# A change to a kernel

A Trainium2 kernel in raw Bass. Each change is traced through the code before it is run; then its result is given, and at the end why.

## The inputs

The reference program's inputs, by name, type and shape:

~~~text
L0_attn_x: float32 [4, 1024, 128]
L0_attn_wq: float32 [128, 32]
L0_attn_bq: float32 [32]
L0_attn_wqc: float32 [32, 0]
L0_attn_bqc: float32 [0]
L0_attn_wqr: float32 [128, 128]
L0_attn_bqr: float32 [128]
L0_attn_wkv: float32 [128, 32]
L0_attn_bkv: float32 [32]
L0_attn_wkr: float32 [128, 128]
L0_attn_bkr: float32 [128]
L0_attn_wkc: float32 [32, 0]
L0_attn_bkc: float32 [0]
L0_attn_wv: float32 [32, 128]
L0_attn_bv: float32 [128]
L0_attn_wo: float32 [128, 128]
L0_attn_bo: float32 [128]
L0_ffn_ln_scale: float32 [128]
L0_ffn_ln_bias: float32 [128]
L0_ffn_gate_w: float32 [8, 128]
L0_ffn_Wg: float32 [8, 128, 256]
L0_ffn_Wu: float32 [8, 128, 256]
L0_ffn_Wd: float32 [8, 256, 128]
L0_ffn_sWg: float32 [128, 256]
L0_ffn_sWu: float32 [128, 256]
L0_ffn_sWd: float32 [256, 128]
~~~

## The kernel

This version passes the check below. Parts that the changes do not touch are left out, as marked.

~~~python
from contextlib import ExitStack
import numpy as np
import concourse.bass as bass
from concourse import mybir
F32 = mybir.dt.float32
F32R = mybir.dt.float32r
BF16 = mybir.dt.bfloat16
I32 = mybir.dt.int32
ALU = mybir.AluOpType
ACT = mybir.ActivationFunctionType
AX_X = mybir.AxisListType.X
P = 128
B, S, E = 4, 1024, 128
H, HD = 16, 8
DC = 32
NE, INTER = 8, 256
# ... lines 17 to 19 left out
CT = 512
NT = CT // P
CHUNKS = B * S // CT
PAIRS = CHUNKS // 2
# ... lines 24 to 32 left out
DMA = 16
TOKENS = B * S
PICKS = 2 * TOKENS
REGION = TOKENS + P
TILES = PICKS // P + NE
SPARE = NE * REGION
SLOTS = SPARE + NE * P
XW = P + 2
COL_W, COL_ID = P, P + 1
PAIR_T = 2 * NT
T_RANK, T_BASE, T_EDGE, T_UPTO, T_TILE, T_DUMP = 0, 64, 128, 160, 224, 296
TAB_N = 368
def exists(i, n):
    return not isinstance(i, int) or 0 <= i < n
def wait(eng, sem, value):
    if not isinstance(value, int) or value > 0:
        eng.wait_ge(sem, value)
# ... lines 50 to 53 left out
def at_row(a, b):
    if isinstance(b, int):
        return a[b]
    dims = " ".join(f"d{i}" for i in range(1, len(a.shape)))
# ... lines 58 to 63 left out
STEPS = [
# ... lines 65 to 75 left out
NS = len(STEPS)
# ... lines 77 to 105 left out
    slots, at = [[] for _ in range(GH * NS)], 0
    for i, item in enumerate(seq):
        at = max(at, i * (GH * NS - 1) // max(N_ITEMS, len(seq)))
# ... lines 109 to 113 left out
FIRST_T = 40
FIRST_P = FIRST_T // 2
NP = TILES // 2
LATE_T = TILES - FIRST_T
SIDE = {"base": (0, 24), "turn": (0, 32), "project": (1, 0), "xf": (2, 36), "logits0": (3, 4), "logits1": (3, 8), "ranks": (3, 28), "count": (3, 30)}
LAST_SIDE = {"logits0": (3, 0), "logits1": (3, 2), "ranks": (3, 13), "count": (3, 15)}
# ... lines 120 to 123 left out
def side_items(g, slot):
    q = side_pair(g)
    places = {**SIDE, **LAST_SIDE} if q == PAIRS - 2 else SIDE
    return [(kind, q) for kind, at in places.items()
            if q >= 0 and at == (g % NG, slot) and (kind != "base" or q == 0) and (kind != "count" or q == PAIRS - 2)]
def units():
    seq = []
    for c in range(CHUNKS):
        if c in (4, 5):
            seq += [("tile", 2 * (c - 4) + i, 0) for i in range(2)]
        if c == CHUNKS - 2:
            seq += [("tile", q, 0) for q in range(4, NP)]
# ... lines 136 to 141 stand in the diff
    order, n = [], 0
    for g in range(-1, G):
        for slot, items in enumerate(wide_items(g)):
            for kind, off, which in items:
                order.append((g, slot, kind, g + off, which, n))
                n += 1
            for kind, q in side_items(g, slot):
                order.append((g, slot, kind, q, 0, None))
    order.append((G, 0, "out", G - 1, 1, n))
# ... lines 151 to 154 left out
def block_kernel(nc, x_d, wq_d, wqs_d, bq_d, wk_d, wks_d, bk_d, wkv_d, bkv_d, wv_d, bv_d, wo_d, bo_d,
# ... lines 156 to 160 left out
    xm_d = nc.dram_tensor("x_mid", (CHUNKS, P, NT, E), F32, kind="Internal").ap()
    xf_d = nc.dram_tensor("xf_turned", (CHUNKS, P, CT), F32, kind="Internal").ap()
    y_d = nc.dram_tensor("expert_rows", (PICKS + TILES * P, P), F32, kind="Internal").ap()
    x_v = x_d.rearrange("b (h t p) e -> b h p t e", h=2, p=P)
    out_v = out_d.rearrange("b (h t p) e -> b h p t e", h=2, p=P)
    with ExitStack() as top:
        ps = top.enter_context(nc.psum_tensor("ps", [P, 8, CT], F32))
# ... lines 168 to 170 left out
        def sem(stack, name):
            return stack.enter_context(nc.semaphore(name))
# ... lines 173 to 179 left out
        tab = sb(top, "tab", [P, TAB_N])
# ... lines 181 to 252 left out
        with ExitStack() as one:
# ... lines 254 to 270 left out
            full = sb(one, "full", [P, 2, 2, CT])
            rest = sb(one, "rest", [P, 2, 2, CT])
            parts = sb(one, "parts", [P, 2, 2, 3, CT], BF16)
# ... lines 274 to 297 left out
            B_XT, B_C, B_V = 0, 5, 6
            block = one.enter_context(nc.Block())
            @block.sync
            def _(sp):
# ... lines 302 to 306 left out
                def store(j, p):
                    c = 2 * j + p
                    at = slice(p * CT, (p + 1) * CT)
                    sp.wait_ge(v_ok, c + 1)
                    qb, kb, vb = at_row(qd, j), at_row(kd, j), at_row(vd, j)
                    sp.dma_start(vb[:, NT * p:NT * p + NT, :], v_st[:, p]).then_inc(stored[p], DMA)
                    sp.wait_ge(low_ok, 2 * c + 2)
                    for i in range(3):
                        for which, dst in enumerate((qb, kb)):
                            sp.dma_start(dst[:, i, :, at], parts[:, p, which, i]).then_inc(stored[p], DMA)
# ... lines 317 to 424 left out
            def _(dve):
                def stats(j, p):
# ... lines 427 to 509 left out
        xs_early = sb(top, "rows", [P, 2, 2, NT, XW])
# ... lines 511 to 514 left out
        st = sb(top, "stats", [P, 2, 2, NT, 6])
# ... lines 516 to 518 left out
        nb = sb(top, "shift", [P, 2, CHUNKS, NT])
# ... lines 520 to 526 left out
        earlier = sb(top, "earlier", [P, P], BF16)
# ... lines 528 to 537 left out
        pos = sb(top, "places", [P, PAIRS, 2, PAIR_T], I32)
# ... lines 539 to 618 left out
        def normalize(act, k, c, src, out, ts):
# ... lines 620 to 623 left out
            for t in ts:
                last = act.activation(out[:, t], src[:, t], ACT.Identity, scale=rstd[:, k, c, t:t + 1],
                                      bias=nb[:, k, c, t:t + 1])
# ... lines 627 to 659 left out
        def stats(dve, k, c, src):
# ... lines 661 to 676 left out
        def shift(dve, k, c):
# ... lines 678 to 822 left out
        with ExitStack() as two:
# ... lines 824 to 840 left out
            oT_ok = sem(two, "oT_ok")
# ... lines 842 to 844 left out
            TILE_RING = 9
            BATCH = 8
            q_words = q_space[:].rearrange("p r h s -> p (r h s)").bitcast(F32)
            k_words = k_space[:].rearrange("p r h s -> p (r h s)").bitcast(F32)
            x_mid = q_words[:, 0:CHUNKS * CT].rearrange("p (c t e) -> p c t e", c=CHUNKS, e=E)
            shared = sb(two, "shared", [P, CHUNKS, NT, E])
            gs, hu, hT = (k_words[:, at:at + 2 * CT].rearrange("p (i n) -> p i n", i=2) for at in (0, 2 * CT, 10 * CT))
            xf_in = k_words[:, 4 * CT:10 * CT].rearrange("p (c n) -> p c n", n=CT)
            yn, yo = (k_words[:, (4 + 2 * i) * CT:(6 + 2 * i) * CT].rearrange("p (r t e) -> p r t e", r=2, e=E) for i in range(2))
# ... lines 854 to 860 stand in the diff
            st2 = sb(two, "out_stats", [P, CHUNKS, NT, 6])
            mv2 = sb(two, "out_mean_var", [P, CHUNKS, NT, 2])
            ve2 = sb(two, "out_var_eps", [P, CHUNKS, NT])
            rstd2 = sb(two, "out_rstd", [P, CHUNKS, NT])
            nb2 = sb(two, "out_shift", [P, CHUNKS, NT])
            over = sb(two, "over", [1, NE, TOKENS // P])
            n_tiles = sb(two, "n_tiles", [1, 3, NE])
            upto = sb(two, "upto", [1, NE, NE])
# ... lines 869 to 874 stand in the diff
            t_hi = sb(two, "tile_hi", [P, 2, 2 * P], F32R)
            t_lo = sb(two, "tile_lo", [P, 2, 2 * P], F32R)
            dump = sb(two, "dump_rows", [P, TILE_RING, 2])
            to = sb(two, "tile_to", [P, TILE_RING, 2], I32)
            x_hi_ok = sem(two, "x_hi_ok")
            x_lo_ok = sem(two, "x_lo_ok")
            xf_back = [sem(two, f"xf_back{i}") for i in range(2)]
            mid_back = sem(two, "mid_back")
            ln2 = sem(two, "ln2")
            rstd2_ok = sem(two, "rstd2_ok")
            normed2 = sem(two, "normed2")
            sh_gate = sem(two, "sh_gate")
            sh_up = sem(two, "sh_up")
            sh_silu = sem(two, "sh_silu")
            sh_hu = sem(two, "sh_hu")
            sh_down = sem(two, "sh_down")
# ... lines 891 to 896 stand in the diff
            xt_in = [sem(two, f"xt_in{r}") for r in range(TILE_RING)]
            xt_turned = sem(two, "xt_turned")
            t_hi_ok = sem(two, "t_hi_ok")
# ... lines 900 to 903 left out
            h_turned = sem(two, "h_turned")
            hT_ok = sem(two, "hT_ok")
            y_made = sem(two, "y_made")
# ... lines 907 to 909 left out
            y_sent = [sem(two, f"y_sent{r}") for r in range(TILE_RING)]
            y_got = [sem(two, f"y_got{k}_{c}") for k in range(2) for c in range(CHUNKS)]
            z_ok = sem(two, "z_ok")
            yo_ok = sem(two, "yo_ok")
            y_out = [sem(two, f"y_out{p}") for p in range(2)]
            B_XT, B_ONE, B_Y, B_HT = 0, 1, 6, 7
            B_ROWS, B_PROJ = (B_Y, B_HT), (B_ONE, B_XT)
            MORE_AT = 2 * PAIR_T * NE
            LAST = PAIRS - 1
            A, Z = CHUNKS - 2, CHUNKS - 1
            block = two.enter_context(nc.Block())
            def of_group(g):
                return [(p, *e) for p, e in enumerate(WIDE) if e[0] == g]
# ... lines 923 to 932 stand in the diff
            def slot_bank(u):
                return 2 + 2 * (u % 2)
            def gated_by(eng, u):
                kind, n, i = UNITS[u]
                if kind == "tile":
                    eng.wait_ge(h_ok, n + 1)
                else:
                    eng.wait_ge(sh_hu, 2 * n + i + 1)
            def read_by(eng, u):
                kind, n, _ = UNITS[u]
                if kind == "tile":
                    eng.wait_ge(h_turned, n + 1)
                else:
                    eng.wait_ge(sh_down, n + 1)
            def kept_before(eng, u):
                for kind, n, i in reversed(UNITS[:u]):
                    if kind == "tile":
                        return eng.wait_ge(y_kept, 2 * n + 2)
                    if i == 1:
                        return eng.wait_ge(sh_kept, n + 1)
            def tile_before(u):
                return u > 0 and UNITS[u - 1][0] == "tile" and u - 1 != LAST_TILE
            @block.sync
            def _(sp):
                def load(g):
                    wait(sp, pv_done, NS * (g - RING + 1))
# ... lines 959 to 988 left out
                for g in range(G):
                    if g + 2 < G:
                        load(g + 2)
                    items = of_group(g)
# ... lines 993 to 1001 left out
                for i in range(2):
                    rows = slice(P * i, P * (i + 1))
# ... lines 1004 to 1013 left out
                sp.dma_start(xs_d[SPARE:].rearrange("(n p) w -> p n w", p=P),
                             empty[:].unsqueeze(1).to_broadcast([P, NE, XW])).then_inc(padded, DMA)
                regs = [sp.alloc_register(f"row{i}") for i in range(FIRST_T)]
                PADS_AT, HALF = 13, LATE_T // 2
                def load_tile(q, lo):
                    r = q % TILE_RING
                    if q >= TILE_RING:
                        sp.wait_ge(y_sent[r], y_sent_until(r, q - TILE_RING))
# ... lines 1022 to 1029 left out
                for q in range(TILE_RING):
                    load_tile(q, 0)
                for c in (A, Z):
                    store_mid(sp, c)
                for c in (A, Z):
                    copy_rows(sp, c)
                for q in range(TILE_RING, PADS_AT):
                    load_tile(q, 0)
                sp.wait_ge(pad_ok, 1)
                sp.load(regs[0:NE], pad_at[0:1, 0:NE])
# ... lines 1040 to 1046 stand in the diff
                sp.wait_ge(padded, DMA * (NE + 1))
                sp.wait_ge(sent, scattered(PAIRS))
                for q in range(FIRST_P, NP):
                    if 2 * (q - FIRST_P) == HALF:
                        sp.load(regs[HALF:LATE_T], row_at[0:1, FIRST_T + HALF:])
# ... lines 1052 to 1063 stand in the diff
            @block.gpsimd
            def _(pool):
                def split_neg(g):
# ... lines 1067 to 1069 left out
                    nc.gpsimd.tensor_scalar(n[0], m, -1.0, None, ALU.mult).then_inc(split, 1)
                    pool.wait_ge(split, 5 * g + 1)
                    nc.gpsimd.tensor_tensor(left[:], m, n[0], ALU.add).then_inc(split, 1)
                    pool.wait_ge(split, 5 * g + 2)
                    nc.gpsimd.tensor_scalar(n[1], left[:], -1.0, None, ALU.mult).then_inc(split, 1)
                    pool.wait_ge(split, 5 * g + 3)
                    nc.gpsimd.tensor_tensor(left[:], left[:], n[1], ALU.add).then_inc(split, 1)
                    pool.wait_ge(split, 5 * g + 4)
                    nc.gpsimd.tensor_scalar(n[2], left[:], -1.0, None, ALU.mult).then_inc(split, 1)
# ... lines 1079 to 1115 left out
                def out_root(c):
                    pool.wait_ge(ln2, 4 * c + 3)
                    nc.gpsimd.tensor_tensor(rstd2[:, c], ve2[:, c], neghalf[:], ALU.pow).then_inc(rstd2_ok, 1)
                def send_rows(q):
# ... lines 1120 to 1122 left out
                    for i in range(2):
                        nc.gpsimd.indirect_dma_start(
                            out=y_d, out_offset=bass.IndirectOffsetOnAxis(ap=to[:, r, i:i + 1], axis=0),
                            in_=yt[:, r, i], in_offset=None).then_inc(y_sent[r], DMA)
                rows_sent(LAST - 1, 12, 4)
                for k in range(2):
                    for c in (A, Z):
# ... lines 1130 to 1132 left out
                first, each_time = 4, 3
                for q in range(NP):
                    send_rows(q)
# ... lines 1136 to 1142 stand in the diff
                def keep_out(g, half):
                    act.wait_ge(pv_done, NS * g + (HALF0, NS)[half])
                    if g > 0:
                        act.wait_ge(wide_used, used_after("out", g - 1, half))
                    act.activation(oT[:, half], ps[:, B_O], ACT.Copy).then_inc(oT_ok, 1)
                def rows_of(c):
                    return xf_in[:, c] if c < A else xfT[:, c % 2]
                def x_high(c):
                    if c < A:
# ... lines 1152 to 1154 left out
                    wait(act, sh_up, 2 * (c - 1))
                    act.activation(x_hi[:, c % 2], rows_of(c), ACT.Copy).then_inc(x_hi_ok, 1)
# ... lines 1157 to 1192 left out
                def keep_shared(c):
                    act.wait_ge(sh_down, c + 1)
                    act.activation(shared[:, c].rearrange("p t e -> p (t e)"), ps[:, B_Y], ACT.Copy).then_inc(sh_kept, 1)
                def norm_proj(c):
                    normalize(act, 0, c, ps[:, B_PROJ[c % 2]].rearrange("p (t e) -> p t e", e=E), at_rows(c), range(NT))
                def keep_hi(q):
                    act.wait_ge(xt_turned, q + 1)
                    wait(act, gu_ok, 2 * (q - 1))
                    act.activation(t_hi[:, q % 2], ps[:, B_XT, 0:2 * P], ACT.Copy).then_inc(t_hi_ok, 1)
# ... lines 1202 to 1206 left out
                def keep_y(q):
                    act.wait_ge(y_made, q + 1)
                    if q >= TILE_RING:
                        act.wait_ge(y_sent[q % TILE_RING], y_sent_until(q % TILE_RING, q - TILE_RING))
                    for i in range(2):
                        act.activation(yt[:, q % TILE_RING, i], ps[:, B_Y, P * i:P * (i + 1)], ACT.Copy,
                                       scale=xt[:, q % TILE_RING, i, COL_W:COL_W + 1]).then_inc(y_kept, 1)
                def chain(u):
                    if u == 2:
                        norm_proj(A)
                    if u == 3:
                        norm_proj(Z)
                    if u == 5:
                        norm_rows(act, A, range(NT))
                    if u == 6:
                        norm_rows(act, Z, range(NT))
                    if u == 7:
                        keep_xf(act, A, B_ONE)
                    if u == 8:
# ... lines 1226 to 1235 stand in the diff
                    else:
                        silu(u, n, i)
                        if i == 0 and n + 1 < CHUNKS:
# ... lines 1239 to 1242 left out
                        keep_hi(u - BEFORE_TILES + 1)
                    if tile_before(u):
                        keep_y(UNITS[u - 1][1])
# ... lines 1246 to 1261 stand in the diff
                def join(g, n):
                    base = JOIN * g
                    b = bm[:, g % 2]
                    def slots(at, *dims):
                        return bass.AP(b.tensor, b.offset + at, [*b.ap[:2], *dims])
                    dve.wait_ge(wide_used, n + 1)
                    v.reduce_max(fours[:], slots(FULL_AT, (4, 4), (1, 4)), AX_X).then_inc(joined, 1)
                    to = slots(1, (TOP_AT - 1, 2), (1, 3))
                    v.tensor_tensor(to, to, slots(28, (3, 2), (4, 3)), ALU.max).then_inc(joined, 1)
                    dve.wait_ge(joined, base + 2)
                    to = slots(2, (TOP_AT - 2, 2), (1, 2))
                    v.tensor_tensor(to, to, slots(33, (-3, 2), (4, 2)), ALU.max).then_inc(joined, 1)
                    dve.wait_ge(joined, base + 3)
                    to = slots(3, (TOP_AT - 3, 2))
                    v.tensor_tensor(to, to, slots(38, (-9, 2)), ALU.max).then_inc(joined, 1)
                    dve.wait_ge(joined, base + 4)
                    v.tensor_tensor(slots(4, (1, 4)), slots(TOP_AT + 3, (-1, 4)), fours[:], ALU.max).then_inc(joined, 1)
                def first_tiles(bank):
                    by_e = [1, FIRST_T, NE]
                    full = S * (PAIRS - 1) // P
                    number = tab[0:1, T_TILE:T_TILE + FIRST_T]
                    edge = tab[0:1, T_EDGE + 1:T_EDGE + 1 + full]
# ... lines 1284 to 1291 stand in the diff
                    dve.wait_ge(first_table, 3)
                    v.reduce_sum(n_tiles[:, 1], upto[:], AX_X).then_inc(first_table, 1)
                    v.memset(used[:, 2, NE:NE + 1], 0.0).then_inc(first_table, 1)
                    dve.wait_ge(first_table, 4)
                    v.tensor_tensor(le[:, 0], n_tiles[:, 1].unsqueeze(1).to_broadcast(by_e),
                                    number.unsqueeze(2).to_broadcast(by_e), ALU.is_le).then_inc(first_table, 1)
                    v.tensor_scalar(used[:, 0, 0:NE], n_tiles[:, 1], float(FIRST_T), None, ALU.min).then_inc(first_table, 1)
                    v.tensor_tensor(used[:, 1, 0:NE], n_tiles[:, 1], n_tiles[:, 0], ALU.subtract).then_inc(first_table, 1)
                    dve.wait_ge(first_table, 6)
                    v.reduce_sum(tl[:, 0], le[:, 0], AX_X).then_inc(first_table, 1)
                    v.tensor_tensor(le[:, 1], le[:, 0], n_tiles[:, 0].unsqueeze(1).to_broadcast(by_e), ALU.mult).then_inc(first_table, 1)
                    dve.wait_ge(first_table, 9)
                    v.tensor_scalar(w_at[:, 0:FIRST_T], tl[:, 0], float(NE - 1), 2.0 * INTER, ALU.min, ALU.mult).then_inc(first_table, 1)
                    v.scalar_tensor_tensor(tl[:, 2], tl[:, 0], float(REGION // P), number, ALU.mult, ALU.add).then_inc(first_table, 1)
                    v.tensor_scalar(used[:, 1, 0:NE], used[:, 1, 0:NE], float(FIRST_T), None, ALU.min).then_inc(first_table, 1)
                    dve.wait_ge(first_table, 10)
                    v.reduce_sum(tl[:, 1], le[:, 1], AX_X).then_inc(first_table, 1)
                    dve.wait_ge(first_table, 14)
                    v.tensor_tensor(tl[:, 3], tl[:, 2], tl[:, 1], ALU.subtract).then_inc(first_table, 1)
                    dve.wait_ge(first_table, 15)
                    v.tensor_scalar(row_at[:, 0:FIRST_T], tl[:, 3], float(P), None, ALU.mult).then_inc(first_table, 1)
                    v.tensor_tensor(used[:, 2, 0:NE], used[:, 0, 0:NE], used[:, 1, 0:NE], ALU.subtract).then_inc(first_table, 1)
# ... lines 1314 to 1386 left out
                for g in range(G):
                    if g == G - 1:
                        dve.wait_ge(late_in, DMA * LATE)
                        for i, es in enumerate((slice(0, 5), slice(5, NE + 1))):
                            v.tensor_copy(w_hi[:, es], w_gu[:, es]).then_inc(hi_ok, 1)
                            dve.wait_ge(hi_ok, i + 1)
                            v.tensor_tensor(w_lo[:, es], w_gu[:, es], w_hi[:, es], ALU.subtract).then_inc(lo_ok, 1)
                    items = of_group(g)
                    for slot in range(GH * NS):
                        side(g, slot)
                        for p, _, at, *rest in items:
                            if at == slot:
                                item(p, *rest)
                def x_low(c):
                    dve.wait_ge(x_hi_ok, c + 1)
                    v.tensor_tensor(x_lo[:, c % 2], xf_in[:, c] if c < A else xfT[:, c % 2], x_hi[:, c % 2],
# ... lines 1403 to 1409 stand in the diff
                    dve.wait_ge(ln2, 4 * c + 1)
                    for t in range(NT):
                        last = v.bn_aggr(mv2[:, c, t], st2[:, c, t])
                    last.then_inc(ln2, 1)
                    dve.wait_ge(ln2, 4 * c + 2)
                    v.tensor_scalar_add(ve2[:, c], mv2[:, c, :, 1], EPS).then_inc(ln2, 1)
                def out_shift(c):
                    dve.wait_ge(rstd2_ok, c + 1)
                    v.scalar_tensor_tensor(nb2[:, c], mv2[:, c, :, 0], -1.0, rstd2[:, c], ALU.mult, ALU.mult).then_inc(ln2, 1)
                def gated(u, c, i):
# ... lines 1420 to 1423 left out
                    v.tensor_tensor(hu[:, u % 2], gs[:, u % 2], ps[:, slot_bank(u) + 1], ALU.mult).then_inc(sh_hu, 1)
# ... lines 1425 to 1427 left out
                def keep_lo(q):
                    dve.wait_ge(t_hi_ok, q + 1)
                    v.tensor_tensor(t_lo[:, q % 2], ps[:, B_XT, 0:2 * P], t_hi[:, q % 2], ALU.subtract).then_inc(t_lo_ok, 1)
                def destination(q):
                    r = q % TILE_RING
                    dve.wait_ge(xt_in[r], DMA * 2 * (q // TILE_RING + 1))
                    if q >= TILE_RING:
                        dve.wait_ge(y_sent[r], y_sent_until(r, q - TILE_RING))
                    v.scalar_tensor_tensor(dump[:, r], xt[:, r, :, COL_ID], float(PICKS), tab[:, T_DUMP + 2 * q:T_DUMP + 2 * q + 2],
                                           ALU.is_ge, ALU.mult).then_inc(dump_ok, 1)
                    dve.wait_ge(dump_ok, q + 1)
                    v.tensor_tensor(to[:, r], dump[:, r], xt[:, r, :, COL_ID], ALU.add).then_inc(to_ok, 1)
                def tile_h(u, q):
# ... lines 1441 to 1443 left out
                    v.tensor_tensor(hu[:, u % 2].rearrange("p (i n) -> p i n", i=2),
                                    gs[:, u % 2].rearrange("p (i n) -> p i n", i=2), ps[:, b:b + 2, INTER:],
                                    ALU.mult).then_inc(h_ok, 1)
                def keep_hT(q):
                    dve.wait_ge(h_turned, q + 1)
# ... lines 1449 to 1497 stand in the diff
                    if u == 2:
                        shift(dve, 0, A)
                        rows_stats(Z)
                    if u == 3:
                        shift(dve, 0, Z)
                        add_mid(dve, A)
                    if u == 4:
                        mid_stats(dve, A)
                        add_mid(dve, Z)
                    if u == 5:
                        shift(dve, 1, A)
# ... lines 1509 to 1525 left out
                        route3(dve, LAST, B_ONE)
                    if u == 17:
# ... lines 1528 to 1537 stand in the diff
                        if n + 2 < NP:
                            keep_lo(n + 2)
                    else:
                        gated(u, n, i)
                        if i == 0 and n + 1 < CHUNKS:
# ... lines 1543 to 1569 stand in the diff
                def reuse(p):
                    _, _, kind, g, _, n = WIDE[p - 2]
                    if n is not None:
# ... lines 1573 to 1583 left out
                    elif kind == "ranks":
                        pe.wait_ge(rt, RT * g + R1 + R2 + 1)
                    elif kind == "base":
                        pe.wait_ge(base_ok, 2)
                    elif kind == "count":
                        pe.wait_ge(first_table, 1)
                def item(p, kind, g, which, n):
                    odd = p % 2
                    reuse(p)
                    if kind == "turn":
                        for i in range(2):
                            turn_at(pe, 2 * g + i, bank_of(p) + i)
# ... lines 1596 to 1630 left out
                def product(g, s, part):
                    half, segs = STEPS[s]
                    first, end = s in (0, HALF0), s in (HALF0 - 1, NS - 1)
# ... lines 1634 to 1660 left out
                for g in range(G):
                    items = of_group(g)
# ... lines 1663 to 1732 left out
                def tile_down(u, q):
# ... lines 1734 to 1741 left out
                    last.then_inc(y_made, 1)
                def chain(u):
# ... lines 1744 to 1751 left out
                    if u == 8:
                        pe.wait_ge(xfT_ok, A + 1)
                        turn_xf(pe, Z, B_ONE)
                    if u == 9:
                        pe.wait_ge(xfT_ok, Z + 1)
                        logits(pe, A, B_ONE)
# ... lines 1758 to 1763 left out
                for u, (kind, n, i) in enumerate(UNITS):
                    before = UNITS[u - 1]
                    if kind == "tile":
                        if 2 * n % BATCH == 0:
# ... lines 1768 to 1774 stand in the diff
                    else:
                        shared_gate(u, n, i)
                    if u == 0:
                        shared_up(u, n, i)
                        for step in range(NS - LAG, NS):
                            for part in range(2):
                                product(G - 1, step, part)
                        turn_at(pe, A, B_ROWS[0])
                    if tile_before(u):
# ... lines 1784 to 1801 left out
def route_tables():
    e, k = np.arange(NE), np.arange(TILES)
    parts = (np.tile(NE - e, PAIR_T), np.tile(REGION * e, PAIR_T), P * np.arange(TOKENS // P),
# ... lines 1805 to 1836 left out
~~~

## The check

Each version is built for the chip and then run in the instruction-level simulator with its race detector on. The run must end, and the outputs must be finite and agree with the reference within bounds. A version can fail by a data race, a semaphore race, a deadlock, NaN or inf, wrong values, a read of memory that it has not written, or a refusal by the build. The simulator fills memory that was never written with NaN and refuses most reads of bytes that still belong to an earlier tile. The race detector takes semaphore waits and drains, with what follows from them, as order. Queue order serves between TensorE's matmuls and transposes, except in the row-tile case below; on another engine it does not order a compute instruction's write after an earlier compute instruction's read, whatever the distance. It also counts as data races, when nothing orders them, two engines on one PSUM bank and 32-partition quadrant, reads included; two matmuls from different row tiles of one tiling mode into one bank and quadrant; and two Pool instructions in which different Q7 cores both read or both write the same 16 partitions, the cores being counted from each operand's start partition. A wait on an engine's compute instruction covers its earlier compute instructions. Most reads of SBUF or PSUM bytes last written under another tensor's name are refused, padding included.

## Change 1, to the kernel above

~~~diff
--- before.py
+++ after.py
@@ -136,6 +136,16 @@
         seq += [("half", c, i) for i in range(2)]
     return seq
 UNITS = units()
+LEFT_P = NP - 8
+OUT_FIRST = 4
+def out_parts():
+    first = UNITS.index(("tile", LEFT_P + 2, 0))
+    parts = {}
+    for c, places in enumerate(((0, 1, 2, 3), (2, 3, 4, 5), (4, 5, 7, 8), (6, 7, 9, 10))):
+        for what, at in zip(("sum", "stats", "shift", "row"), places):
+            parts.setdefault(first + at, []).append((what, c))
+    return {u: sorted(p, key=lambda e: ("shift", "stats", "sum", "row").index(e[0])) for u, p in parts.items()}
+OUT_PARTS = out_parts()
 LAST_TILE = UNITS.index(("tile", NP - 1, 0))
 BEFORE_TILES = UNITS.index(("tile", 0, 0)) - 1
 def wide_order():
@@ -854,7 +864,9 @@
             x_words = expT[:].rearrange("p r h n -> p (r h n)")
             xt = x_words[:, 0:TILE_RING * 2 * XW].rearrange("p (r i w) -> p r i w", r=TILE_RING, w=XW)
             yt = x_words[:, TILE_RING * 2 * XW:TILE_RING * 2 * (XW + E)].rearrange("p (r i e) -> p r i e", r=TILE_RING, e=E)
-            y_in = x_words[:, 0:2 * CHUNKS * CT].rearrange("p (c k t e) -> p c k t e", c=CHUNKS, k=2, e=E)
+            places = [x_words[:, TILE_RING * 2 * (XW + E) + 2 * CT * c:TILE_RING * 2 * (XW + E) + 2 * CT * (c + 1)] for c in range(3)]
+            places += [k_words[:, 8 * CT:10 * CT]] + [x_words[:, 2 * CT * c:2 * CT * (c + 1)] for c in range(CHUNKS - OUT_FIRST)]
+            y_in = [a.rearrange("p (k t e) -> p k t e", k=2, e=E) for a in places]
             empty = sb(two, "empty", [P, XW])
             x_hi = sb(two, "rows_hi", [P, 2, CT], F32R)
             x_lo = sb(two, "rows_lo", [P, 2, CT], F32R)
@@ -869,6 +881,16 @@
             le = q_words[0:1, 10 * CT:10 * CT + 2 * FIRST_T * NE].rearrange("p (i k e) -> p i k e", i=2, e=NE)
             tl = q_words[0:1, 10 * CT + 2 * FIRST_T * NE:10 * CT + 2 * FIRST_T * NE + 5 * FIRST_T].rearrange("p (i k) -> p i k", i=5)
             used = sb(two, "used", [1, 3, NE + 1])
+            def words(at, *dims):
+                names = [f"d{i}" for i in range(len(dims))]
+                return q_words[0:1, at:at + int(np.prod(dims))].rearrange(
+                    f"p ({' '.join(names)}) -> p {' '.join(names)}", **dict(zip(names, dims)))
+            le3 = words(8 * CT + 4 * (2 * NT), 2, LATE_T, 2 * NE)
+            over3 = words(8 * CT + 4 * (2 * NT), NE, TOKENS // P)
+            upto2 = words(10 * CT + 64, 2, NE, NE)
+            have, segs, ends, starts = (words(11 * CT + 344 + 2 * NE * i, 2, NE) for i in range(4))
+            row0 = words(11 * CT + 344 + 8 * NE, 2 * NE + 1)
+            row_step = words(11 * CT + 345 + 10 * NE, 2 * NE)
             pad_at = sb(two, "pad_at", [1, NE], I32)
             row_at = sb(two, "row_at", [1, TILES], I32)
             w_at = sb(two, "w_at", [1, TILES], I32)
@@ -891,6 +913,7 @@
             sh_kept = sem(two, "sh_kept")
             first_table = sem(two, "first_table")
             late_table = sem(two, "late_table")
+            held_ok = sem(two, "held_ok")
             empty_ok = sem(two, "empty_ok")
             pad_ok = sem(two, "pad_ok")
             padded = sem(two, "padded")
@@ -923,10 +946,10 @@
             def bank_of(p):
                 return 2 * (p % 2)
             def y_sent_until(r, q):
-                return DMA * 2 * ((q - r) // TILE_RING + 1)
+                return DMA * 2 * (q // TILE_RING + 1)
             def get_y(eng, c, k):
                 rows = slice(TOKENS * k + CT * c, TOKENS * k + CT * (c + 1))
-                eng.dma_start(y_in[:, c, k], y_d[rows].rearrange("(t p) e -> p t e", p=P)).then_inc(y_got[CHUNKS * k + c], DMA)
+                eng.dma_start(y_in[c][:, k], y_d[rows].rearrange("(t p) e -> p t e", p=P)).then_inc(y_got[CHUNKS * k + c], DMA)
             def store(sp, c):
                 sp.wait_ge(yo_ok, c + 1)
                 sp.dma_start(out_v[c // 2, c % 2], yo[:, c % 2]).then_inc(y_out[c % 2], DMA)
@@ -1040,7 +1063,7 @@
                 for e in range(NE):
                     at = sp.snap(regs[e], min_val=0, max_val=SPARE - P)
                     sp.dma_start(xs_d[bass.ds(at, P), :], empty[:]).then_inc(padded, DMA)
-                sp.wait_ge(late_table, 15)
+                sp.wait_ge(late_table, 18)
                 sp.load(regs[0:HALF], row_at[0:1, FIRST_T:FIRST_T + HALF])
                 for q in range(PADS_AT, FIRST_P):
                     load_tile(q, 0)
@@ -1052,12 +1075,21 @@
                     load_tile(q, FIRST_T)
                     if q - FIRST_P < CHUNKS:
                         get_mid(q - FIRST_P)
-                for r in range(TILE_RING):
-                    sp.wait_ge(y_sent[r], y_sent_until(r, NP - TILE_RING + r))
-                for c in range(CHUNKS):
+                def sent_to(n):
+                    for q in range(n - TILE_RING, n):
+                        sp.wait_ge(y_sent[q % TILE_RING], y_sent_until(q % TILE_RING, q))
+                sp.wait_ge(x_lo_ok, A)
+                sent_to(LEFT_P)
+                for c in range(OUT_FIRST):
                     for k in range(2):
                         get_y(sp, c, k)
-                for c in range(CHUNKS):
+                for c in range(2):
+                    store(sp, c)
+                sent_to(NP)
+                for c in range(OUT_FIRST, CHUNKS):
+                    for k in range(2):
+                        get_y(sp, c, k)
+                for c in range(2, CHUNKS):
                     store(sp, c)
                 for p in range(2):
                     sp.wait_ge(y_out[p], DMA * PAIRS)
@@ -1136,7 +1168,9 @@
                     lo = each_time * (q - first)
                     if 0 <= lo < 2 * PAIR_T:
                         rows_sent(LAST, lo, min(each_time, 2 * PAIR_T - lo))
-                for c in range(CHUNKS):
+                    if q in (LEFT_P + 2, LEFT_P + 4):
+                        out_root((q - LEFT_P - 2) // 2)
+                for c in range(2, CHUNKS):
                     out_root(c)
             @block.scalar
             def _(act):
@@ -1226,10 +1260,23 @@
                         keep_xf(act, Z, B_ONE)
                     if u == 10:
                         exps(act, LAST)
+                def out_norm(c):
+                    wait(act, yo_ok, c - 1)
+                    act.wait_ge(ln2, 4 * c + 4)
+                    for t in range(NT):
+                        last = act.activation(yn[:, c % 2, t], shared[:, c, t], ACT.Identity, scale=rstd2[:, c, t:t + 1],
+                                              bias=nb2[:, c, t:t + 1])
+                    last.then_inc(normed2, 1)
+                def keep_hT(q):
+                    act.wait_ge(h_turned, q + 1)
+                    act.wait_ge(y_made, q - 1)
+                    act.activation(hT[:, q % 2], ps[:, B_HT], ACT.Copy).then_inc(hT_ok, 1)
                 keep_out(G - 1, 1)
                 keep_at(act, A, B_ROWS[0])
                 for u, (kind, n, i) in enumerate(UNITS):
                     if kind == "tile":
+                        if n > LEFT_P + 1:
+                            keep_hT(n - 1)
                         tile_silu(u, n)
                         if n + 2 < NP:
                             keep_hi(n + 2)
@@ -1246,16 +1293,15 @@
                     elif u > 0 and UNITS[u - 1][2] == 1:
                         keep_shared(UNITS[u - 1][1])
                     if u == LAST_TILE:
+                        keep_hT(n)
                         keep_y(n)
                     chain(u)
+                    for what, c in OUT_PARTS.get(u, ()):
+                        if what == "shift":
+                            out_norm(c)
                 keep_shared(CHUNKS - 1)
-                for c in range(CHUNKS):
-                    wait(act, yo_ok, c - 1)
-                    act.wait_ge(ln2, 4 * c + 4)
-                    for t in range(NT):
-                        last = act.activation(yn[:, c % 2, t], shared[:, c, t], ACT.Identity, scale=rstd2[:, c, t:t + 1],
-                                              bias=nb2[:, c, t:t + 1])
-                    last.then_inc(normed2, 1)
+                for c in range(OUT_FIRST, CHUNKS):
+                    out_norm(c)
             @block.vector
             def _(dve):
                 v.memset(ps[:, B_O, :], 0.0).then_inc(zeroed, 1)
@@ -1284,8 +1330,13 @@
                     dve.wait_ge(counted, 1)
                     v.tensor_tensor(over[:, :, 0:full], ps[0:1, bank, 0:NE].unsqueeze(2).to_broadcast([1, NE, full]),
                                     edge.unsqueeze(1).to_broadcast([1, NE, full]), ALU.is_ge).then_inc(first_table, 1)
+                    v.tensor_tensor(over3[:, :, 0:full], ps[0:1, bank, 0:NE].unsqueeze(2).to_broadcast([1, NE, full]),
+                                    tab[0:1, T_EDGE:T_EDGE + full].unsqueeze(1).to_broadcast([1, NE, full]),
+                                    ALU.is_gt).then_inc(held_ok, 1)
                     dve.wait_ge(first_table, 1)
                     v.reduce_sum(n_tiles[:, 0], over[:, :, 0:full], AX_X).then_inc(first_table, 1)
+                    dve.wait_ge(held_ok, 1)
+                    v.reduce_sum(have[:, 0], over3[:, :, 0:full], AX_X).then_inc(held_ok, 1)
                     dve.wait_ge(first_table, 2)
                     v.tensor_tensor(upto[:], tab[0:1, T_UPTO:T_UPTO + NE * NE].rearrange("p (a b) -> p a b", b=NE),
                                     n_tiles[:, 0].unsqueeze(1).to_broadcast([1, NE, NE]), ALU.mult).then_inc(first_table, 1)
@@ -1403,7 +1454,19 @@
                                     ALU.subtract).then_inc(x_lo_ok, 1)
                 x_low(0)
                 item(len(WIDE), *WIDE[-1][2:])
+                def out_sum(c):
+                    dve.wait_ge(sh_kept, c + 1)
+                    for k in range(2):
+                        dve.wait_ge(y_got[CHUNKS * k + c], DMA)
+                        wait(dve, z_ok, (2 * c + 1) * k)
+                        v.tensor_tensor(shared[:, c], shared[:, c], y_in[c][:, k], ALU.add).then_inc(z_ok, 1)
+                def out_row(c):
+                    dve.wait_ge(normed2, c + 1)
+                    dve.wait_ge(mid_back, DMA * CHUNKS)
+                    wait(dve, y_out[c % 2], DMA * (c // 2))
+                    v.tensor_tensor(yo[:, c % 2], yn[:, c % 2], x_mid[:, c], ALU.add).then_inc(yo_ok, 1)
                 def out_stats(c):
+                    dve.wait_ge(z_ok, 2 * c + 2)
                     for t in range(NT):
                         last = v.bn_stats(st2[:, c, t], shared[:, c, t])
                     last.then_inc(ln2, 1)
@@ -1449,49 +1512,62 @@
                     wait(dve, y_made, q - 1)
                     v.tensor_copy(hT[:, q % 2], ps[:, B_HT]).then_inc(hT_ok, 1)
                 def late_tiles(part):
-                    by_e = [1, LATE_T, NE]
+                    by_s = [1, LATE_T, 2 * NE]
                     number = tab[0:1, T_TILE:T_TILE + LATE_T]
                     edge = tab[0:1, T_EDGE:T_EDGE + TOKENS // P]
+                    region_at = tab[0:1, T_BASE:T_BASE + NE].unsqueeze(1).to_broadcast([1, 2, NE])
                     count = ps[0:1, B_ONE, MORE_AT:MORE_AT + NE]
-                    le2, tl2 = le[:, :, 0:LATE_T], tl[:, :, 0:LATE_T]
+                    all_ends = ends.rearrange("p a b -> p (a b)")
+                    tl2 = tl[:, :, 0:LATE_T]
                     if part == 0:
                         dve.wait_ge(counted, 2)
                         dve.wait_ge(first_table, 17)
+                        dve.wait_ge(held_ok, 2)
                         v.tensor_tensor(pad_at[:], count, tab[0:1, T_BASE:T_BASE + NE], ALU.add).then_inc(pad_ok, 1)
                         v.tensor_tensor(over[:], count.unsqueeze(2).to_broadcast([1, NE, TOKENS // P]),
                                         edge.unsqueeze(1).to_broadcast([1, NE, TOKENS // P]), ALU.is_gt).then_inc(late_table, 1)
                         dve.wait_ge(late_table, 1)
-                        v.reduce_sum(n_tiles[:, 0], over[:], AX_X).then_inc(late_table, 1)
+                        v.reduce_sum(have[:, 1], over[:], AX_X).then_inc(late_table, 1)
+                        v.tensor_tensor(segs[:, 0], have[:, 0], used[:, 2, 0:NE], ALU.subtract).then_inc(late_table, 1)
                         dve.wait_ge(late_table, 2)
-                        v.tensor_tensor(n_tiles[:, 2], n_tiles[:, 0], used[:, 2, 0:NE], ALU.subtract).then_inc(late_table, 1)
-                        v.tensor_tensor(used[:, 0, 0:NE], used[:, 2, 1:NE + 1], used[:, 2, 0:NE], ALU.subtract).then_inc(late_table, 1)
-                        dve.wait_ge(late_table, 3)
-                        v.tensor_tensor(upto[:], tab[0:1, T_UPTO:T_UPTO + NE * NE].rearrange("p (a b) -> p a b", b=NE),
-                                        n_tiles[:, 2].unsqueeze(1).to_broadcast([1, NE, NE]), ALU.mult).then_inc(late_table, 1)
+                        v.tensor_tensor(segs[:, 1], have[:, 1], have[:, 0], ALU.subtract).then_inc(late_table, 1)
+                        dve.wait_ge(late_table, 4)
+                        v.tensor_tensor(upto2, tab[0:1, T_UPTO:T_UPTO + NE * NE].rearrange("p (a b) -> p a b", b=NE)
+                                        .unsqueeze(1).to_broadcast([1, 2, NE, NE]),
+                                        segs.unsqueeze(2).to_broadcast([1, 2, NE, NE]), ALU.mult).then_inc(late_table, 1)
                         dve.wait_ge(late_table, 5)
-                        v.reduce_sum(n_tiles[:, 1], upto[:], AX_X).then_inc(late_table, 1)
+                        v.reduce_sum(ends, upto2, AX_X).then_inc(late_table, 1)
                     if part == 1:
-                        dve.wait_ge(late_table, 4)
-                        v.tensor_tensor(used[:, 1, 0:NE], n_tiles[:, 2], used[:, 0, 0:NE], ALU.subtract).then_inc(late_table, 1)
                         dve.wait_ge(late_table, 6)
-                        v.tensor_tensor(le2[:, 0], n_tiles[:, 1].unsqueeze(1).to_broadcast(by_e),
-                                        number.unsqueeze(2).to_broadcast(by_e), ALU.is_le).then_inc(late_table, 1)
+                        v.tensor_scalar(ends[:, 1], ends[:, 1], ends[:, 0, NE - 1:NE], None, ALU.add).then_inc(late_table, 1)
+                        dve.wait_ge(late_table, 7)
+                        v.tensor_tensor(le3[:, 0], all_ends.unsqueeze(1).to_broadcast(by_s),
+                                        number.unsqueeze(2).to_broadcast(by_s), ALU.is_le).then_inc(late_table, 1)
+                        v.tensor_tensor(starts, have, ends, ALU.subtract).then_inc(late_table, 1)
                         dve.wait_ge(late_table, 8)
-                        v.reduce_sum(tl2[:, 0], le2[:, 0], AX_X).then_inc(late_table, 1)
-                        v.tensor_tensor(le2[:, 1], le2[:, 0], used[:, 1, 0:NE].unsqueeze(1).to_broadcast(by_e),
+                        v.reduce_sum(tl2[:, 0], le3[:, 0], AX_X).then_inc(late_table, 1)
+                        dve.wait_ge(late_table, 9)
+                        v.scalar_tensor_tensor(row0[:, 0:2 * NE].rearrange("p (a b) -> p a b", a=2), starts, float(P), region_at,
+                                               ALU.mult, ALU.add).then_inc(late_table, 1)
+                        v.tensor_scalar(row0[:, 2 * NE:], ends[:, 1, NE - 1:NE], -float(P), float(SPARE), ALU.mult,
+                                        ALU.add).then_inc(late_table, 1)
+                    if part == 2:
+                        dve.wait_ge(late_table, 10)
+                        v.scalar_tensor_tensor(tl2[:, 1], le3[:, 0, :, NE - 1], -float(NE), tl2[:, 0], ALU.mult,
+                                               ALU.add).then_inc(late_table, 1)
+                        dve.wait_ge(late_table, 12)
+                        v.tensor_tensor(row_step, row0[:, 1:], row0[:, 0:2 * NE], ALU.subtract).then_inc(late_table, 1)
+                        dve.wait_ge(late_table, 13)
+                        v.tensor_scalar(w_at[:, FIRST_T:], tl2[:, 1], float(NE - 1), 2.0 * INTER, ALU.min,
                                         ALU.mult).then_inc(late_table, 1)
-                        dve.wait_ge(late_table, 9)
-                        v.tensor_scalar(w_at[:, FIRST_T:], tl2[:, 0], float(NE - 1), 2.0 * INTER, ALU.min,
+                        dve.wait_ge(late_table, 14)
+                        v.tensor_tensor(le3[:, 1], le3[:, 0], row_step.unsqueeze(1).to_broadcast(by_s),
                                         ALU.mult).then_inc(late_table, 1)
-                        v.scalar_tensor_tensor(tl2[:, 2], tl2[:, 0], float(REGION // P), number, ALU.mult,
-                                               ALU.add).then_inc(late_table, 1)
-                        dve.wait_ge(late_table, 10)
-                        v.reduce_sum(tl2[:, 1], le2[:, 1], AX_X).then_inc(late_table, 1)
-                        dve.wait_ge(late_table, 13)
-                        v.tensor_tensor(tl2[:, 3], tl2[:, 2], tl2[:, 1], ALU.subtract).then_inc(late_table, 1)
-                        dve.wait_ge(late_table, 14)
-                        v.tensor_scalar(row_at[:, FIRST_T:], tl2[:, 3], used[:, 2, 0:1], float(P), ALU.add,
-                                        ALU.mult).then_inc(late_table, 1)
+                        dve.wait_ge(late_table, 16)
+                        v.reduce_sum(tl2[:, 2], le3[:, 1], AX_X).then_inc(late_table, 1)
+                        dve.wait_ge(late_table, 17)
+                        v.scalar_tensor_tensor(row_at[:, FIRST_T:], tl2[:, 2], row0[:, 0:1], tab[0:1, T_DUMP:T_DUMP + LATE_T],
+                                               ALU.add, ALU.add).then_inc(late_table, 1)
                 def chain(u):
                     if u == 1:
                         rows_stats(A)
@@ -1528,10 +1604,12 @@
                         late_tiles(0)
                     if u == 18:
                         late_tiles(1)
+                    if u == 19:
+                        late_tiles(2)
                 for u, (kind, n, i) in enumerate(UNITS):
                     if kind == "tile":
                         destination(n)
-                    if tile_before(u):
+                    if tile_before(u) and UNITS[u - 1][1] <= LEFT_P:
                         keep_hT(UNITS[u - 1][1])
                     if kind == "tile":
                         tile_h(u, n)
@@ -1543,27 +1621,18 @@
                             x_low(n + 1)
                     if u in (BEFORE_TILES - 1, BEFORE_TILES):
                         keep_lo(u - BEFORE_TILES + 1)
-                    if u == LAST_TILE:
-                        keep_hT(n)
                     chain(u)
-                def out_row(c):
-                    dve.wait_ge(normed2, c + 1)
-                    dve.wait_ge(mid_back, DMA * CHUNKS)
-                    wait(dve, y_out[c % 2], DMA * (c // 2))
-                    v.tensor_tensor(yo[:, c % 2], yn[:, c % 2], x_mid[:, c], ALU.add).then_inc(yo_ok, 1)
-                for c in range(CHUNKS + 2):
+                    for what, c in OUT_PARTS.get(u, ()):
+                        {"sum": out_sum, "stats": out_stats, "shift": out_shift, "row": out_row}[what](c)
+                out_row(OUT_FIRST - 1)
+                for c in range(OUT_FIRST, CHUNKS + 2):
                     if c < CHUNKS:
-                        dve.wait_ge(sh_kept, c + 1)
-                        for k in range(2):
-                            dve.wait_ge(y_got[CHUNKS * k + c], DMA)
-                            wait(dve, z_ok, (2 * c + 1) * k)
-                            v.tensor_tensor(shared[:, c], shared[:, c], y_in[:, c, k], ALU.add).then_inc(z_ok, 1)
-                    if 1 <= c <= CHUNKS:
+                        out_sum(c)
+                    if OUT_FIRST < c <= CHUNKS:
                         out_shift(c - 1)
                     if c < CHUNKS:
-                        dve.wait_ge(z_ok, 2 * c + 2)
                         out_stats(c)
-                    if c >= 2:
+                    if c >= OUT_FIRST + 2:
                         out_row(c - 2)
             @block.tensor
             def _(pe):
@@ -1768,7 +1837,7 @@
                             if n == 0:
                                 pe.wait_ge(first_table, 11)
                             if n == FIRST_P:
-                                pe.wait_ge(late_table, 11)
+                                pe.wait_ge(late_table, 15)
                             lo = 2 * n % (2 * BATCH)
                             pe.load(regs[lo:lo + BATCH], w_at[0:1, 2 * n:2 * n + BATCH])
                         tile_gate_up(u, n, 0)
~~~

### Trace

1. Hunks in order.
   - `LEFT_P`, `out_parts`: schedule for the outputs of chunks 0 to 3.
   - `y_in`: split into places in `x_words` and `k_words`.
   - New views on `q_words` (`le3`, `over3`, `upto2`, `have` to `row_step`) and semaphore `held_ok`.
   - SP: `late_table` wait 15 to 18, `sent_to`, earlier `get_y`/`store`.
   - Pool: `out_root(0)` and `out_root(1)` inside the tile loop.
   - ACT: `out_norm`, `keep_hT` for tiles 29 to 35.
   - DVE: second compare in `first_tiles` (PSUM count bank, `held_ok`), `out_sum`/`out_row` moved, `late_tiles` in three parts.
   - PE: `late_table` wait 11 to 15.

2. Numbers. `TILES` = 72, `NP` = 36, `FIRST_T` = 40, `LATE_T` = 32, `LEFT_P` = 28. Units: halves 0-3 are u 0-7, tiles 0,1 u 8,9, tiles 2,3 u 12,13, tiles 4..35 u 16..47, halves 6,7 u 48..51. `first` = 42. Chunk 0 has sum 42, stats 43, shift 44, row 45; chunk 1 has 44-47; chunk 2 has 46, 47, 49, 50; chunk 3 has 48, 49, 51, 52. Unit 52 does not exist, and `out_row(OUT_FIRST - 1)` after the loop supplies it.

3. Do tiles below pair 28 hold every pick of chunks 0 to 3? Three pairs give 6144 picks. Rounded up per expert that is at most 55 tiles, and floors total at least 41, so the first table takes 40. Segment 0 has at most 15 tiles, numbers 40 to 54, below 56. Held.

4. Late table by hand. over 1, `have[1]` 2, `segs[0]` 3, `segs[1]` 4, `upto2` 5, `ends` 6; the shift of `ends[1]` 7, `le3[0]` 8, `starts` 9, `tl2[0]` 10, `row0` 11 and 12; `tl2[1]` 13, `row_step` 14, `w_at` 15, `le3[1]` 16, `tl2[2]` 17, `row_at` 18. Each wait covers its operands, PE's 15 is `w_at`, SP's 18 is `row_at`. For tile n of a segment, `have - ends + n` ends at `have - 1`. Past the total, index 16 yields `SPARE - P*total`, plus P·n if the dump table holds P times the tile number; its construction is left out. Index 8 or more loses `NE` for the weights.

5. Do the views collide? `le3` 4128..5152, `le` 5120..5760, `upto2` 5184..5312, `tl` 5760..5960, `have` from 5976, `row0` 6040..6057, `row_step` 6057..6073. `le3` and `upto2` overlap old `le`, and `over3` shares `le3`. `dve.wait_ge(first_table, 17)` and `dve.wait_ge(held_ok, 2)` precede the late writes. Whatever the left-out lines place in 4096..5120 is not visible.

6. `y_in` places. Chunks 0-2 occupy `x_words` 4644..7716, beyond both rings. Chunk 3 takes `k_words` 8·CT..10·CT, the old `xf_in[4]` and `[5]`; `sp.wait_ge(x_lo_ok, A)` says six `x_low` reads are done, each after its `x_high`. Chunks 4-7 take 0..4096 over the rings, after `sent_to(NP)`. `y_sent_until`: q = 27 gives 128 and q = 19 gives 96; tile 28's send follows `keep_y(28)`, which waits for 96, so no other increment meets that wait.

7. Could the early work lock up? `out_sum(0)` at u 42 needs sends through 27; `keep_y(27)` runs at u 40. `out_root(0)` follows `send_rows(30)`, kept at u 43, and needs `ln2` 3 from u 43. `out_root(2)` needs `send_rows(35)`, kept at u 47, while shift 2 sits at u 49. `store(0)` and `store(1)` need rows at u 45 and 47, and precede `sent_to(36)`; row 2 needs `store(0)` only. No cycle shows. `ln2` order also holds, as shift sorts before stats at u 49.

8. `keep_hT`: DVE takes tiles to 28, ACT 29 to 34 at n = 30 to 35, and 35 at `LAST_TILE`. `act.wait_ge(y_made, q - 1)` frees `hT[q % 2]` from tile q-2. `hT_ok` now has two incrementers, ordered if PE waits for `hT_ok` before rewriting `B_HT`, in left-out lines.

9. The `first_tiles` addition deserves its neighbours. The old compare reads `ps[0:1, bank, 0:NE]` and does `.then_inc(first_table, 1)`. Directly after it the new compare reads the same `ps[0:1, bank, 0:NE]` and does `.then_inc(held_ok, 1)`. Who frees that bank for PE? `reuse(p)` looks at `WIDE[p - 2]`, and for that kind does `elif kind == "count": pe.wait_ge(first_table, 1)`. Value 1 is reached when the first compare completes; the second may still be reading. No printed wait on PE names `held_ok`; the only ones are DVE's own.

10. Might later order cover it? `count` sits at slot 15 of group 15. What follows there is `out` of groups 14 and 15 and the final `out` at (G, 0), then the units, which write banks 2 and up from u 0 (`slot_bank(0)` = 2). `bank_of` gives 0 or 2. An `out` item's data come from ACT (`oT_ok`), and from DVE `keep_out` waits only on `wide_used` for the previous group. If an `out` between makes PE wait for a DVE item issued after `first_tiles`, the read is covered. The exact `WIDE` indices and the unit-entry waits are left out, so this escape is not shown. The printed release for the count bank remains one instruction too early.

11. The Trainium skill's PSUM page says that a PE write and a VectorE read of one bank and quadrant at once collide, whichever bytes they touch, and asks for semaphore guards by bank. The count read is on partition 0, quadrant 0, which any `out` or gate product also writes. Finite time between them is no order for a race detector.

12. Other new operands: `upto2` has three free dims, and each PSUM-reading compare has one PSUM input. The early y reads cover rows 0..2047 and 4096..6143, disjoint from rows tiles past 28 write, since those carry later chunks or dump rows.

13. Weighing: table arithmetic, placement and cross-engine schedule close as far as printed. The single open fault is the second read of the count bank, released to PE by `first_table` 1 while that read signals `held_ok`. The forecast is a PSUM data race between PE's next write of that bank and DVE's second compare, with a pass possible if left-out waits cover it.

Verdict before the run: it fails with a data race (chance of passing: 36 in 100).

### Result

The version failed with a data race.

~~~text
PsumBankConflict: PSUM bank conflict (core 0): PE WRITE(ps) and the earlier DVE READ(ps) both use PSUM bank 0, partitions 0-31, and nothing orders them: the earlier instruction is DVE instruction #842 and engine PE is only synchronized with DVE instructions through #841.
Prior Instruction I-6593 : DVE TensorTensor out=[dt.float32@q_space_set+4128:[[6144, 1], [32, 8], [1, 24]]] in=[dt.float32@ps_set:[[4096, 1], [1, 8], [0, 24]], dt.float32@tab_set+128:[[368, 1], [0, 8], [1, 24]]] op=AluOpType.is_gt  update:S[held_ok]++1
Current Instruction I-12325 :  PE Matmult wait:S[oT_ok]>=31 out=[dt.float32@ps_set:[[4096, 128], [1, 128]]] in=[dt.float32@identf_set:[[128, 128], [1, 128]], dt.float32@x_in_set:[[1024, 128], [1, 128]]] start_tensor_calc=True stop_tensor_calc=True is_transpose=True tile_size=(128, 128) tile_position=(0, 0) 
~~~

## Trying a fix

Step 9 found this fault. DVE #842 is I-6593, the `over3` compare that signals `held_ok`. #841 is the `over` compare that gives `first_table` 1. I-12325 writes bank 0 after synchronizing only through #841. The repair must put both bank reads at or before that increment; exchanging them also serves any other wait for it.

~~~diff
--- before.py
+++ after.py
@@ -1329,9 +1329,9 @@
                     edge = tab[0:1, T_EDGE + 1:T_EDGE + 1 + full]
                     dve.wait_ge(counted, 1)
-                    v.tensor_tensor(over[:, :, 0:full], ps[0:1, bank, 0:NE].unsqueeze(2).to_broadcast([1, NE, full]),
-                                    edge.unsqueeze(1).to_broadcast([1, NE, full]), ALU.is_ge).then_inc(first_table, 1)
                     v.tensor_tensor(over3[:, :, 0:full], ps[0:1, bank, 0:NE].unsqueeze(2).to_broadcast([1, NE, full]),
                                     tab[0:1, T_EDGE:T_EDGE + full].unsqueeze(1).to_broadcast([1, NE, full]),
                                     ALU.is_gt).then_inc(held_ok, 1)
+                    v.tensor_tensor(over[:, :, 0:full], ps[0:1, bank, 0:NE].unsqueeze(2).to_broadcast([1, NE, full]),
+                                    edge.unsqueeze(1).to_broadcast([1, NE, full]), ALU.is_ge).then_inc(first_table, 1)
                     dve.wait_ge(first_table, 1)
                     v.reduce_sum(n_tiles[:, 0], over[:, :, 0:full], AX_X).then_inc(first_table, 1)
~~~

The wait for `first_table` 1 now names the second reader of the count bank, and a wait on an engine's compute instruction covers its earlier compute instructions, so PE is ordered after both. The two compares share only inputs, and every count of `first_table` and `held_ok` stays. The risk is a second fault that the first one hid: the views on `q_words` beside left-out ones, the early row loads from `y_d`, or the move of `keep_hT` to ACT. Chance of passing: 74 in 100.

The patched version passed the check.

The run confirms the exchange under the same check, though the patched version was not run on a chip. It cures the fault: both bank reads end by the increment that PE waits for. No wait or part of the change is lost; `first_table` 1 and what waits for it now also follow the `over3` compare. The try's "The repair must put both bank reads at or before that increment" is too strong: a wait for `held_ok` 1 in the `count` branch of `reuse(p)` would order PE after both reads as well. None of the forecast's risks showed.

## Why change 1 failed

The rule is in the Trainium skill's PSUM page and in the check: two engines on one bank and 32-partition quadrant need order. In the passing kernel the single compare signalled `first_table`, so PE's wait covered the last reader there. A chip would be harmed if the two overlap: the page gives a `PSUM_COLLISION` error and wrong data in the read. Not run on a chip.

The trace in hindsight. The forecast was right, by the right cause. Step 9 decided it.

Step 10 is false in "the units, which write banks 2 and up": `turn_xf(pe, Z, B_ONE)` at u 8 writes bank 1. The finding does not depend on it.

Step 10 left open whether an unseen wait covers the read; the message settles that none does, and that the bank is 0. Its group 15 rested on left-out lines; the count in `oT_ok>=31` agrees, as 2·15 + 1 = 31. Step 8's `hT_ok` doubt and step 5's doubt about 4096..5120 rested on left-out lines too; the patched version changes neither and passes the check.

To carry over. When a change adds another reader of a PSUM bank, check that the waits which the writing engine has passed before it writes the bank again cover every reader, not only the first.
